# A change to a kernel

A Trainium2 kernel in raw Bass. Each change is traced through the code before it is run; then its result is given, and at the end why.

## The inputs

From the reference program:

~~~python
kernel_name = 'mk_xattn_ffn_d1_seqx_r4_9c85bd'
~~~

The reference program's inputs, by name, type and shape:

~~~text
x: float32 [8, 512, 256]
ctx_1024: float32 [8, 512, 256]
L0_xattn_Wq: float32 [256, 256]
L0_xattn_Wkv: float32 [256, 512]
L0_xattn_Wo: float32 [256, 256]
L0_xattn_rel_bias: float32 [32, 16]
L0_ffn_gate_weight: float32 [32, 256]
L0_ffn_e_score_correction_bias: float32 [32]
L0_ffn_experts_gate_up: float32 [32, 256, 256]
L0_ffn_experts_down: float32 [32, 256, 128]
L0_ffn_shared_gate_w: float32 [256, 256]
L0_ffn_shared_up_w: float32 [256, 256]
L0_ffn_shared_down_w: float32 [256, 256]
~~~

## The kernel

This version passes the check below. Parts that the changes do not touch are left out, as marked.

~~~python
import numpy as np
import concourse.bass as bass
import concourse.mybir as mybir
from contextlib import ExitStack
F32 = mybir.dt.float32
BF16 = mybir.dt.bfloat16
I32 = mybir.dt.int32
U32 = mybir.dt.uint32
ALU = mybir.AluOpType
ACT = mybir.ActivationFunctionType
X = mybir.AxisListType.X
P = 128
B, S, E = 8, 512, 256
H, D = 16, 16
TB = S // P
# ... lines 16 to 21 left out
def runs(pairs_):
    first = [i for i in pairs_ if i - 1 not in pairs_]
    last = [i for i in pairs_ if i + 1 not in pairs_]
    return [(2 * pairs_.index(i), 2 * i, 2 * (j - i + 1)) for i, j in zip(first, last)]
# ... lines 26 to 39 left out
CH = 2 * TB * 4
ON_POOL = [2 * (k // 8) + k % 2 in POOL_PAIRS for k in range(CH)]
NS = H * TB
NE, TOPK, NG, TOPG, SCALE = 32, 6, 8, 4, 2.5
# ... lines 44 to 49 left out
NY = TOPK * B * S
SENT = -1e30
class Count:
    def __init__(self, sem, per=1, ahead=2):
        self.sem, self.per, self.ahead = sem, per, ahead
    def value(self, n, part=None):
        return (n + self.ahead) * self.per + (self.per if part is None else part)
def stand_alone(eng, passed):
    eng.sem_inc(passed, 1)
def build(nc, a, out):
    ctx = ExitStack()
    counts = []
    def sem(name):
        return ctx.enter_context(nc.semaphore(name))
    def count(name, per=1, ahead=2):
        c = Count(sem(name), per, ahead)
        counts.append(c)
        return c
    def dram(name, shape, dt):
        return nc.dram_tensor(name, shape, dt, kind="Internal").ap()
    with ctx:
        sc = dict(
# ... lines 72 to 76 left out
            negmax=dram("negmax", [B, 3, NS, P], BF16),
# ... lines 78 to 83 left out
        c1, c2 = project_counts(count, sem), attend_counts(count, sem)
        c3, c4, c5 = route_counts(count, sem), expert_counts(count, sem), combine_counts(count, sem)
        with ExitStack() as held:
            ident = held.enter_context(nc.sbuf_tensor("ident", [P, P], F32))
            identb = held.enter_context(nc.sbuf_tensor("identb", [P, P], BF16))
# ... lines 89 to 96 left out
            project(nc, a, sc, counts, sem, c1, c2, passed, ident, identb, near, weights[:, 0:2 * TB * S], qs, ks)
            with nc.sbuf_tensor("acc", [P, B, TB, E], F32) as acc:
                attend(nc, a, sc, c2, c3, passed, ident, identb, near, nearb, qs, ks, tiles, weights, c4["weights"], spare, acc, ready)
                experts(nc, a, sc, c4, c5, passed, ident, tiles, weights, acc, ready)
                combine(nc, a, sc, c5, passed, ident, acc, weights, out)
class Tables:
    def __init__(self, es, nc, a, sc, sem, ident, identb, banks, small, diagonals, rest, parts):
        def sb(name, shape, dt=F32):
            return es.enter_context(nc.sbuf_tensor("tb_" + name, shape, dt))
        self.a, self.sc, self.ident, self.identb = a, sc, ident, identb
        self.loaded, self.dve, self.pe, self.act, self.out = (sem("tb_" + n) for n in ("loaded", "dve", "pe", "act", "out"))
        self.rel, self.relmax, self.relT = sb("rel", [H, BUCKETS]), sb("relmax", [H, 1]), sb("relT", [BUCKETS, H])
        self.oh_diag, self.oh_far = sb("oh_diag", [BUCKETS, DIAG]), sb("oh_far", [BUCKETS, TB * S])
        self.ediag, self.krows32 = sb("ediag", [H, DIAG]), sb("krows32", [KS - ROW_MAX, S])
        self.krows16 = sb("krows16", [KS - ROW_MAX, S], BF16)
# ... lines 112 to 114 left out
    def load(self, sp):
        for dst, src in ((self.ident, "eye"), (self.rel, "rel_bias"), (self.oh_diag, "onehot_diag"), (self.oh_far, "onehot_far"),
# ... lines 117 to 128 left out
    def less_max(self, v):
        dve = self.dve
        v.wait_ge(self.loaded, 80)
        v.tensor_copy(self.identb[:, :], self.ident[:, :]).then_inc(dve, 1)
# ... lines 133 to 137 left out
    def split_far(self, v):
        dve, fparts, frest = self.dve, self.fparts, self.frest
        v.wait_ge(self.pe, 3)
        for k in range(TB):
            at = slice(k * S, (k + 1) * S)
            v.tensor_copy(fparts[:, 0, at], self.pf[k]).then_inc(dve, 1)
        v.wait_ge(dve, 4 + TB)
        for k in range(TB):
            at = slice(k * S, (k + 1) * S)
# ... lines 147 to 154 left out
    def diagonals_out(self, s):
        s.wait_ge(self.pe, 2)
        s.copy(self.ediag[:, :], self.pd).then_inc(self.act, 1)
    def products(self, t):
        t.wait_ge(self.dve, 3)
        t.transpose(self.pt, self.frest[:, 0, 0:BUCKETS], self.ident[0:H, 0:H]).then_inc(self.pe, 1)
# ... lines 161 to 167 left out
def project_counts(count, sem):
    return dict(
        weights=sem("pr_weights"), near_in=sem("pr_near_in"), half=sem("pr_half"),
        x_in=[count(f"pr_x_in{u}", 16) for u in range(2)], c_in=[count(f"pr_c_in{u}", 16) for u in range(2)],
        parts_out=[count(f"pr_parts_out{u}", 16) for u in range(2)], v_out=[count(f"pr_v_out{u}", 16) for u in range(2)],
        stats=count("pr_stats", 8), rstd=count("pr_rstd", 2), xn=count("pr_xn", TB),
        tp=count("pr_tp", 2), xnT=count("pr_xnT", 2), mm=count("pr_mm", 4), part1=count("pr_part1", 4),
        rest=count("pr_rest", 4), part2=count("pr_part2", 4), part3=count("pr_part3", 4),
        vmm=count("pr_vmm", 2), v=count("pr_v", 2),
    )
def project(nc, a, sc, counts, sem, c, c2, passed, ident, identb, near, scratch, qs, ks):
    def pair(name, shape, dt=F32):
        return [es.enter_context(nc.sbuf_tensor(f"pr_{name}{u}", shape, dt)) for u in range(2)]
    with ExitStack() as es:
# ... lines 182 to 190 left out
        tables = Tables(es, nc, a, sc, sem, ident, identb, qk, tp[1], tp[0], scratch, ks[:, 1, :, :])
# ... lines 192 to 297 left out
        def _(s):
            def xnT_out(n, u):
                for i in range(EC):
                    s.wait_ge(c["tp"].sem, c["tp"].value(n, i + 1))
                    s.wait_ge(c["mm"].sem, c["mm"].value(n - 2, 2))
                    s.copy(xnT[u][:, i, :], tp[i][:, :]).then_inc(c["xnT"].sem, 1)
            def body(n, u, it, last):
                s.wait_ge(c["parts_out"][u].sem, c["parts_out"][u].value(it - 1))
                for w in range(4 + 1):
                    if w < 4:
                        s.wait_ge(c["mm"].sem, c["mm"].value(n, w + 1))
                        s.copy(parts[u][:, w, 0, :], qk[w][:, :]).then_inc(c["part1"].sem, 1)
                    if w >= 1:
                        s.wait_ge(c["rest"].sem, c["rest"].value(n, w))
                        s.copy(parts[u][:, w - 1, 1, :], rest[(w - 1) % 2][:, :]).then_inc(c["part2"].sem, 1)
                s.wait_ge(c["v_out"][u].sem, c["v_out"][u].value(it - 1))
                for i in range(2):
                    s.wait_ge(c["vmm"].sem, c["vmm"].value(n, i + 1))
                    s.copy(vt[u][:, :, 2 * i:2 * i + 2, :],
# ... lines 317 to 327 left out
        def _(t_):
            def transposes(n, u):
                for i in range(EC):
                    t_.wait_ge(c["xn"].sem, c["xn"].value(n))
                    t_.wait_ge(c["xnT"].sem, c["xnT"].value(n - 1, i + 1))
                    for t in range(TB):
                        last = t_.transpose(tp[i][:, t * P:(t + 1) * P], xn[u][:, t, i * P:(i + 1) * P], ident[:, :])
# ... lines 335 to 361 left out
            t_.wait_ge(tables.dve, FAR_READ)
            t_.wait_ge(c["weights"], 32)
            with t_.Fori(0, B // 2 - 1) as it:
                for u in range(2):
                    body(it * 2 + u, u, it, False)
            body(B - 2, 0, B // 2 - 1, False)
            body(B - 1, 1, B // 2 - 1, True)
def attend_counts(count, sem):
    return dict(
        once=sem("at_once"), rows=sem("at_rows"), raw_in=sem("at_raw_in"), near=sem("at_near"), near_rest=sem("at_near_rest"),
# ... lines 372 to 378 stand in the diff
    )
NH2 = NS // 2
CATCH_UP = 4
def score_tiles(k, first):
    if not first:
        return [(1, 2 * k), (1, 2 * k + 1)]
    if k < CATCH_UP:
        return [(0, NS - 4 * (CATCH_UP - k) + i) for i in range(4)]
# ... lines 387 to 393 stand in the diff
AT_O = [14, 20, 28]
RT_ADD, RT_STATS, RT_AGGR, RT_RSTD, RT_XN, RT_XT, RT_LG = (11, 13), (12, 14), 16, 16, 18, (22, 24), 26
# ... lines 396 to 405 stand in the diff
    heads = slice(H // 2 * half, H // 2 * (half + 1))
    for i, (qi, ki) in enumerate(TERMS):
        for k, dst, part in ((0, qs, qi), (1, ks, ki)):
            src = sc["parts"][bass.ds(n, 1), k, heads.start * D:heads.stop * D, part, :].rearrange("o (h d) s -> (o d) h s", d=D)
            sp.dma_start(dst[i * D:(i + 1) * D, odd, heads, :], src).then_inc(loaded[half].sem, 16)
def near_range(kb):
    lo, hi = kb * P + NEAR_LO, kb * P + NEAR_LO + NEAR_W
    return max(lo, 0), min(hi, S), max(lo, 0) - lo
def route_counts(count, sem):
    return dict(
        once=sem("rt_once"), init=sem("rt_init"), end=sem("rt_end"), pads=sem("rt_pads"), padrow=sem("rt_padrow"),
        tab=sem("rt_tab"), tiles=sem("rt_tiles"), dummy=sem("rt_dummy"), base_out=count("rt_base_out", 16),
        scat=[count(f"rt_scat{u}", 16 * TB * TOPK, 0) for u in range(2)],
        shift=count("rt_shift", 2), stats=count("rt_stats", 8), rstd=count("rt_rstd", 2), xn=count("rt_xn", TB), tp=count("rt_tp", 2),
        xT=count("rt_xT", 2), lg=count("rt_lg"), ex=count("rt_ex", 2), r=count("rt_r", R_STEPS),
        cnt=count("rt_cnt"), up=count("rt_up", 2), silu=count("rt_silu", 2), h=count("rt_h", 4),
        dn=count("rt_dn", 2), base=count("rt_base", 2),
# ... lines 423 to 428 left out
def attend(nc, a, sc, c, r, passed, ident, identb, near, nearb, qs, ks, tiles, weights, weights_in, spare, acc, ready):
    with ExitStack() as es:
        def sb(name, shape, dt=F32):
            return es.enter_context(nc.sbuf_tensor("at_" + name, shape, dt))
        def rt(name, shape, dt=F32):
            return es.enter_context(nc.sbuf_tensor("rt_" + name, shape, dt))
        def pair(name, shape, dt=F32):
            return [rt(f"{name}{u}", shape, dt) for u in range(2)]
        def ps(name, shape, dt=F32):
            return es.enter_context(nc.psum_tensor("at_" + name, shape, dt))
        wo = sb("wo", [P, EC, E])
        vt = sb("vt", [P, TB, H, VW])
        vc = spare[:, 0:TB * E].rearrange("p (g k w) -> p g k w", g=H // 4, k=TB)
        pr = [sb(f"pr{i}", [P, 2, S]) for i in range(4)]
        o_sb = [sb(f"o_sb{i}", [P, S]) for i in range(2)]
        raw = [b[:, :, :].rearrange("p j s -> p (j s)")[:, 0:2 * NEAR_W].rearrange("p (h w) -> p h w", h=2) for b in pr[0:len(PE_PAIRS)]]
        rc = sb("rc", [P, TB, 4])
# ... lines 446 to 452 stand in the diff
        before32, half = rt("before32", [P, P]), rt("half", [P, TB])
        rows, slots = pair("rows", [P, TB, ROWW]), pair("slots", [P, TB, TOPK], U32)
        pairs = [b[:, :, E:ROWW].rearrange("p t (e c) -> p t e c", c=2) for b in rows]
        rows_i = [b[:, :, :, 1].bitcast(I32) for b in pairs]
        xT = [acc[:, n, :, :].rearrange("p t (c q) -> p c t q", c=EC) for n in range(B)]
        nmean = rt("nmean", [P, TB])
        st, mv, var, rstd = rt("st", [P, TB, 6]), rt("mv", [P, TB, 2]), rt("var", [P, TB]), rt("rstd", [P, TB])
        ex, sig, sfc = rt("ex", [P, TB, NE]), rt("sig", [P, TB, NE]), rt("sfc", [P, TB, NE])
        gmax, gtop, gleft = rt("gmax", [P, TB, NG]), rt("gtop", [P, TB, 8]), rt("gleft", [P, TB, NG])
        cand, left, top = rt("cand", [P, TB, NE + 8]), rt("left", [P, TB, NE + 8]), rt("top", [P, TB, 8])
        selb, wgt = rt("selb", [P, TB + 1, NE], BF16), rt("wgt", [P, TB, NE + 1])
        wsum, winv = rt("wsum", [P, TB]), rt("winv", [P, TB])
        carry, key, ktop = rt("carry", [P, NE]), rt("key", [P, TB, NE]), rt("ktop", [P, TB, 8])
        first_row, nil = rt("first_row", [P, NE]), rt("nil", [P, NE])
        h = [pr[u] for u in range(2)]
        sg = [pr[2 + u][:, 0, :] for u in range(2)]
        padrow, padidx = rt("padrow", [P, ROWW]), rt("padidx", [P, NE], I32)
        held, ends, ntile, nti = rt("held", [P, NE]), rt("ends", [P, NE]), rt("ntile", [P, NE]), rt("nti", [P, NE], I32)
        index, ind, ind2 = rt("index", [P, 2]), rt("ind", [P, 2, NE]), rt("ind2", [P, 2, NE])
        ring = rt("ring", [P, YR])
        num, start, tab_i = rt("num", [P, 2]), rt("start", [P, 2]), rt("tab_i", [P, 3, 2], I32)
        sp_ = [ps(f"s{i}", [P, S]) for i in range(3)]
# ... lines 475 to 481 stand in the diff
        up, down = [(st_[0], st_[1]), (st_[2], sp_[0])], [b[:, :].rearrange("p (t e) -> p t e", e=E) for b in sp_[1:3]]
        block = es.enter_context(nc.Block())
        x_rows = a["x"].rearrange("(b t p) e -> b p t e", b=B, t=TB)
        pieces = [("up", 0, 0), ("up", 0, 1)]
        for n in range(1, B):
            pieces += [("up", n, 0), ("down", n - 1, 0), ("up", n, 1), ("down", n - 1, 1)]
        pieces += [("down", B - 1, 0), ("down", B - 1, 1)]
        def pad(eng, experts):
            with eng.Fori(experts.start // 4, experts.stop // 4) as e4:
                for e in range(4):
                    at = eng.value_load(padidx[0:1, bass.ds(e4 * 4 + e, 1)], min_val=0, max_val=PADS - P)
                    eng.dma_start(sc["slots"][bass.ds(at, P), :], padrow[:, :]).then_inc(r["pads"], 16)
# ... lines 494 to 500 stand in the diff
                sp.dma_start(qs[ROW_MAX:ROW_FAR, n % 2, H // 2 * i:H // 2 * (i + 1), :].rearrange("t h s -> t (h s)"),
                             sc["negmax"][n:n + 1, :, NH2 * i:NH2 * (i + 1)].rearrange("o t c q -> (o t) (c q)")).then_inc(c["nm_in"][i].sem, 16)
            def values_in(n):
                sp.dma_start(vc[:, :, :, :], sc["v"][n]).then_inc(c["v_in"].sem, 16)
            def residual(n):
                sp.wait_ge(c["x1_out"].sem, c["x1_out"].value(n - 2))
                sp.wait_ge(r["xn"].sem, r["xn"].value(n - 2))
                sp.dma_start(x1[n % 2][:, :, :], x_rows[n]).then_inc(c["res"].sem, 16)
            def store(n):
                sp.wait_ge(c["x1"].sem, c["x1"].value(n))
# ... lines 511 to 518 left out
            for dst_, src in ((gate, a["gateT"].rearrange("(c p) e -> p c e", p=P)), (wsh, a["shared"]), (wsd, a["shared_dn"]),
                              (ebias, a["ebias"].to_broadcast([P, NE])),
                              (regions, a["regions"]), (before32, a["before"])):
                sp.dma_start(dst_[tuple(slice(None) for _ in dst_.shape)], src).then_inc(r["once"], 16)
            for n in range(B):
# ... lines 524 to 533 left out
                if n + 2 < B:
                    sp.wait_ge(c["st"].sem, c["st"].value(n, CH))
# ... lines 536 to 540 left out
            for i in range(B):
                part = slice(i * (NE // B * WE), (i + 1) * (NE // B * WE))
# ... lines 543 to 548 left out
            sp.wait_ge(r["end"], T_LAST)
            sp.dma_start(sc["tiletab"].rearrange("w p c -> p w c"), tab_i[:, :, :]).then_inc(r["tab"], 16)
            pad(sp, range(NE // 2))
            sp.wait_ge(r["tab"], 16)
            sp.dma_start(tiles[:, :, :], sc["tiletab"].rearrange("w p c -> (w p c)").rearrange("(o w i) -> o w i", o=1, w=3)).then_inc(r["tiles"], 16)
            pad(sp, range(NE // 2, NE))
            sp.wait_ge(c["x1_out"].sem, c["x1_out"].value(B - 1))
            sp.wait_ge(r["tiles"], 16)
            sp.wait_ge(r["dummy"], 16)
            sp.wait_ge(r["pads"], 16 * NE)
        @block.vector
        def _(v):
# ... lines 561 to 581 stand in the diff
                v.wait_ge(c["on"].sem, c["on"].value(n, g))
                v.reciprocal(rc[:, :, :], heads[:, :, :, D]).then_inc(c["rc"].sem, 1)
                v.wait_ge(c["rc"].sem, c["rc"].value(n, g + 1))
                v.wait_ge(c["onp"].sem, c["onp"].value(n - 1))
                v.tensor_tensor(on[:, :, 4 * g * D:4 * (g + 1) * D].rearrange("p t (h d) -> p t h d", d=D), heads[:, :, :, 0:D],
                                rc[:, :, :].rearrange("p t (h o) -> p t h o", o=1).to_broadcast([P, TB, 4, D]), ALU.mult).then_inc(c["on"].sem, 1)
            def add_residual(n, i):
                v.wait_ge(c["wo"].sem, c["wo"].value(n, i + 1))
                if i == 0:
                    v.wait_ge(c["res"].sem, c["res"].value(n))
                half_ = x1[n % 2][:, 2 * i:2 * i + 2, :]
                v.tensor_add(half_, mp[:, :, :].rearrange("p a b -> p (a b)").rearrange("p (t e) -> p t e", e=E), half_).then_inc(c["x1"].sem, 1)
# ... lines 594 to 611 left out
            def choose(b):
# ... lines 613 to 645 left out
                step(lambda: v.memset(top[:, :, TOPK:8], SENT))
# ... lines 647 to 658 left out
                assert done[0] == R_CHOSEN, done
# ... lines 660 to 662 left out
                step(*[lambda t=t: v.tensor_tensor_scan(rows_i[u][:, t, :], m_sel[:, t * NE:(t + 1) * NE], first_row[:, :],
                                                        float(b * S * TOPK + t * TOPK), ALU.add, ALU.add) for t in range(TB)])
# ... lines 665 to 667 left out
                assert done[0] == R_COUNTED, done
# ... lines 669 to 671 left out
                step(lambda: v.tensor_scalar(slots[u][:, :, :], ktop[:, :, 0:TOPK], -1.0, None, ALU.add))
                assert done[0] == R_STEPS, done
            def tables():
# ... lines 675 to 690 left out
                step(lambda: v.tensor_tensor(ind[:, :, :], i3(index[:, :]), e3(ends[:, :]), ALU.is_ge))
# ... lines 692 to 696 left out
                step(lambda: v.tensor_sub(start[:, :], index[:, :], start[:, :]))
                step(lambda: v.tensor_scalar(start[:, :], start[:, :], float(P), None, ALU.mult))
                step(lambda: v.scalar_tensor_tensor(start[:, :], num[:, :], float(REG), start[:, :], ALU.mult, ALU.add))
                step(lambda: v.tensor_scalar(tab_i[:, 0, :], start[:, :], float(PADS), None, ALU.min))
                step(lambda: v.tensor_scalar(ready[:, :], ring[:, :], ends[:, NE - 1:NE], None, ALU.add))
                step(lambda: v.tensor_scalar(ready[:, :], ready[:, :], 3, None, ALU.logical_shift_right))
                step(lambda: v.tensor_scalar(ready[:, :], ready[:, :], 1.0, 16.0, ALU.max, ALU.mult))
                assert done[0] == T_LAST and YR == 8
            choices = {}
            def choosing(b, steps):
                if b not in choices:
                    choices[b] = choose(b)
                for _ in range(steps):
                    next(choices[b], None)
# ... lines 711 to 718 stand in the diff
                        for ahead, j in score_tiles(k, first):
# ... lines 720 to 727 stand in the diff
                        if k in RT_ADD:
                            add_residual(n - 1, RT_ADD.index(k))
                        if k in RT_STATS:
                            at = 2 * RT_STATS.index(k)
                            stats(n - 1, range(at, at + 2))
                        if k == RT_AGGR:
                            aggregate(n - 1)
                        if k in RT_CHOOSE:
                            choosing(n - 1, RT_CHOOSE[k])
                    if n >= 2:
                        if k in RT_CHOOSE_ON:
# ... lines 739 to 741 left out
            def tail():
                for k in range(len(pieces) + 1):
# ... lines 744 to 749 left out
                    if k in TAIL_WO:
                        add_residual(B - 1, TAIL_WO.index(k))
                    if k == TAIL_STATS:
                        stats(B - 1, range(2))
                        stats(B - 1, range(2, TB))
                        aggregate(B - 1)
                    if k in TAIL_CHOOSE:
                        choosing(B - 1, min(TAIL_CHOOSE_STEPS, 14 - TAIL_CHOOSE_STEPS * TAIL_CHOOSE.index(k)))
                    if k == TAIL_COUNT_LAST:
                        choosing(B - 1, 4)
                        tables()
                    if k >= 1:
                        what, b, i = pieces[k - 1]
                        if what == "up":
# ... lines 764 to 771 stand in the diff
            v.tensor_copy(before[:, :], before32[:, :]).then_inc(r["init"], 1)
            v.tensor_scalar(carry[:, :], regions[:, :], 1.0, None, ALU.add).then_inc(r["init"], 1)
            v.wait_ge(r["init"], 13)
            for n in range(B):
                batch(n)
            tail()
        @block.scalar
        def _(s):
            def exp(n, k):
                s.wait_ge(c["pv"].sem, c["pv"].value(n, (k - 4) // 2 + 1))
# ... lines 782 to 784 left out
                    s.activation(pr[k % 4][:, j, :], st_[m % 3][:, :], ACT.Exp).then_inc(c["ex"].sem, 1)
            def o_out(n, g):
                s.wait_ge(c["pv"].sem, c["pv"].value(n, 4 * g + 4))
                s.wait_ge(c["op"].sem, c["op"].value(n, g - 1))
                s.copy(o_sb[g % 2][:, :], op[:, :]).then_inc(c["o"].sem, 1)
            def v_out(n, g):
                if g == 0:
                    s.wait_ge(c["v_in"].sem, c["v_in"].value(n))
                s.copy(vt[:, :, 4 * g:4 * g + 4, 0:D], vc[:, g, :, :].rearrange("p k (h d) -> p k h d", d=D)).then_inc(c["v"].sem, 1)
            def onT_out(n, i):
# ... lines 795 to 804 stand in the diff
                    if b >= 2:
                        s.wait_ge(r["scat"][b % 2].sem, r["scat"][b % 2].value(b // 2 - 1))
                s.activation(rows[b % 2][:, t, 0:E], x1[b % 2][:, t, :], ACT.Identity, bias=nmean[:, t:t + 1],
                             scale=rstd[:, t:t + 1]).then_inc(r["xn"].sem, 1)
            def xT_out(b, i):
                s.wait_ge(r["tp"].sem, r["tp"].value(b, i + 1))
                s.copy(xT[b][:, i, :, :], mp[:, :, :]).then_inc(r["xT"].sem, 1)
            def logits_exp(b):
                s.wait_ge(r["lg"].sem, r["lg"].value(b))
                s.wait_ge(r["r"].sem, r["r"].value(b - 1, 1))
# ... lines 815 to 821 left out
            def shared_out(b, i):
                s.wait_ge(r["dn"].sem, r["dn"].value(b, i + 1))
                s.copy(acc[:, b, 2 * i:2 * i + 2, :], down[i]).then_inc(r["base"].sem, 1)
            def batch(n):
                first, last = n == 0, n == B - 1
                for k in range(CH):
                    if not first:
                        if k == 2:
                            o_out(n - 1, 3)
                            v_out(n, 3)
                        if k - 1 in (AT_ON0, AT_ON1):
                            onT_out(n - 1, (AT_ON0, AT_ON1).index(k - 1))
                        if RT_XN < k <= RT_XN + TB:
                            normalise(n - 1, k - 1 - RT_XN)
                        if k - 1 in RT_XT:
                            xT_out(n - 1, RT_XT.index(k - 1))
                        if k - 1 == RT_LG:
                            logits_exp(n - 1)
                    if k in (10, 18, 26):
# ... lines 841 to 850 stand in the diff
                for k in range(len(pieces)):
                    if k in TAIL_ON:
                        onT_out(B - 1, TAIL_ON.index(k))
                    if k == TAIL_XN:
                        for t in range(TB):
                            normalise(B - 1, t)
                    if k in TAIL_XT:
                        xT_out(B - 1, TAIL_XT.index(k))
                    if k == TAIL_LG:
                        logits_exp(B - 1)
# ... lines 861 to 865 left out
            def near_part(p):
                for i in range(len(PE_PAIRS)):
                    if p:
                        s.wait_ge(c["near_rest"], (p - 1) * len(PE_PAIRS) + i + 1)
                    s.copy(nearb[:, p, 2 * i:2 * i + 2, :], raw[i]).then_inc(c["near"], 1)
            s.wait_ge(c["raw_in"], 16 * len(PE_PAIRS))
            near_part(0)
            for h_ in range(0, HP, 2):
                s.activation(near[:, h_:h_ + 2, :], near[:, h_:h_ + 2, :], ACT.Exp).then_inc(c["near"], 1)
            near_part(1)
            s.wait_ge(c["v_ones"], 2)
# ... lines 877 to 883 stand in the diff
        @block.gpsimd
        def _(g_):
            def near_bias(n, k):
                g, kb, two = k // 8, k // 2 % TB, k % 2
                lo, hi, at = near_range(kb)
                h_ = 2 * POOL_PAIRS.index(2 * g + two)
                g_.wait_ge(c["ex"].sem, c["ex"].value(n, 2 * k + 2))
                g_.tensor_tensor(pr[k % 4][:, :, lo:hi], pr[k % 4][:, :, lo:hi], near[:, h_:h_ + 2, at:at + hi - lo],
                                 ALU.mult).then_inc(c["mul"].sem, 1)
            def norm(b):
# ... lines 894 to 903 left out
            def scatter(b, i):
                t, j = i // TOPK, i % TOPK
                if i == 0:
                    g_.wait_ge(r["r"].sem, r["r"].value(b))
                    stand_alone(g_, passed)
                g_.indirect_dma_start(sc["slots"], bass.IndirectOffsetOnAxis(ap=slots[b % 2][:, t, j:j + 1], axis=0),
                                      rows[b % 2][:, t, :], None).then_inc(r["scat"][b % 2].sem, 16)
# ... lines 911 to 927 left out
            g_.iota(first_row[:, 0:1], [[0, 1]], base=-1, channel_multiplier=TB * TOPK, allow_small_or_imprecise_dtypes=True).then_inc(init, 1)
            g_.iota(index[:, :], [[1, 2]], base=0, channel_multiplier=2, allow_small_or_imprecise_dtypes=True).then_inc(init, 1)
            g_.iota(ring[:, :], [[-1, YR]], base=YR - 1, channel_multiplier=0, allow_small_or_imprecise_dtypes=True).then_inc(init, 1)
            g_.wait_ge(init, 11)
            near_rest(1)
            g_.memset(padrow[:, E:ROWW].rearrange("p (e c) -> p e c", c=2)[:, :, 1].bitcast(I32), 1 << 20).then_inc(r["padrow"], 1)
            g_.wait_ge(c["near"], NEAR_DONE)
            for n in range(B):
                for k in range(CH):
                    if ON_POOL[k]:
# ... lines 938 to 947 stand in the diff
                if i == 6:
                    norm(B - 1)
                scatter(B - 2, i)
            for i in range(TB * TOPK):
                scatter(B - 1, i)
            for u in range(2):
                g_.wait_ge(r["scat"][u].sem, r["scat"][u].value(B // 2 - 1))
        @block.tensor
        def _(t):
            def scores(n, j):
                h_, qb = j // TB, j % TB
                if j == 0 or j >= 3:
                    t.wait_ge(c["mx"].sem, c["mx"].value(n, max(j - 2, 0)))
                if j in (0, NH2):
                    stack = c["stack"][j // NH2]
                    t.wait_ge(stack.sem, stack.value(n))
                t.matmul(sp_[j % 3][:, :], qs[0:KQ, n % 2, h_, qb * P:(qb + 1) * P], ks[0:KQ, n % 2, h_, :], start=True, stop=True).then_inc(c["s"].sem, 1)
            def chunk(n, k, between):
                g, kb, two = k // 8, k // 2 % TB, k % 2
                if k in (0, CH // 2):
                    nm_in = c["nm_in"][k // (CH // 2)]
                    t.wait_ge(nm_in.sem, nm_in.value(n))
                for j in range(2):
# ... lines 971 to 978 left out
                    if not ON_POOL[k]:
                        lo, hi, at = near_range(kb)
                        for p in range(3):
                            last = t.matmul(st_[m % 3][:, lo:hi], identb[:, :], nearb[:, p, 2 * PE_PAIRS.index(2 * g + two) + j, at:at + hi - lo],
# ... lines 983 to 998 left out
            def o_back(n, g, misc_free):
                t.wait_ge(c["o"].sem, c["o"].value(n, g + 1))
                misc_free()
                for q in range(TB):
                    last = t.transpose(mp[:, q, :], o_sb[g % 2][:, q * P:(q + 1) * P], ident[:, :])
                last.then_inc(c["op"].sem, 1)
            def on_back(n, i):
# ... lines 1006 to 1009 left out
                for q in range(TB):
                    last = t.transpose(mp[:, q, :], on[:, q, i * P:(i + 1) * P], ident[:, :])
                last.then_inc(c["onp"].sem, 1)
            def project_out(n, i):
                if i == 0:
                    t.wait_ge(c["onT"].sem, c["onT"].value(n))
                else:
                    t.wait_ge(c["x1"].sem, c["x1"].value(n, 1))
                out = mp[:, :, :].rearrange("p a b -> p (a b)")
                for q in range(2):
                    for i2 in range(EC):
                        last = t.matmul(out[:, q * E:(q + 1) * E], onT[:, i2, (2 * i + q) * P:(2 * i + q + 1) * P], wo[:, i2, :],
# ... lines 1022 to 1033 stand in the diff
                    misc_free()
                else:
                    t.wait_ge(r["xT"].sem, r["xT"].value(b, 1))
                for q in range(TB):
                    last = t.transpose(mp[:, q, :], rows[b % 2][:, q, i * P:(i + 1) * P], ident[:, :])
                last.then_inc(r["tp"].sem, 1)
            def logits(b):
                t.wait_ge(r["xT"].sem, r["xT"].value(b))
                for q in range(TB):
                    for i in range(EC):
                        last = t.matmul(m_lg[:, q, :], xT[b][:, i, q, :], gate[:, i, :], start=(i == 0), stop=(i == EC - 1))
                last.then_inc(r["lg"].sem, 1)
            def count(b, misc_free):
                t.wait_ge(r["r"].sem, r["r"].value(b, R_SELECTED))
                misc_free()
                t.matmul(m_sel, identb[:, :], selb[:, 0:TB, :], start=True, stop=True)
                t.matmul(m_cnt, before[:, :], selb[:, :, :], start=True, stop=False)
                for q in range(TB):
                    last = t.matmul(m_cnt[:, q + 1:TB + 1, :], ones[:, :], selb[:, q:q + 1, :].to_broadcast([P, TB - q, NE]),
                                    start=False, stop=(q == TB - 1))
                last.then_inc(r["cnt"].sem, 1)
# ... lines 1055 to 1068 left out
            def batch(n):
                first, last = n == 0, n == B - 1
                def counted():
                    t.wait_ge(r["r"].sem, r["r"].value(n - 2, R_COUNTED))
                for k in range(CH):
                    todo = [] if last else score_tiles(k, first)
                    def one():
                        if todo:
                            ahead, j = todo.pop(0)
                            scores(n + ahead, j)
                    chunk(n, k, one)
                    one()
                    if k == 1 and not first:
                        values(n - 1, CH // 2 - 1)
                    if k % 2 and k >= 3:
                        values(n, (k - 3) // 2)
# ... lines 1085 to 1091 stand in the diff
                            o_back(n - 1, 3, lambda: (t.wait_ge(c["nmT"].sem, c["nmT"].value(n)),
                                                      t.wait_ge(c["on"].sem, c["on"].value(n - 1, 3))))
                        if k in (AT_ON0, AT_ON1):
                            on_back(n - 1, (AT_ON0, AT_ON1).index(k))
                        if k in (AT_WO0, AT_WO1):
                            project_out(n - 1, (AT_WO0, AT_WO1).index(k))
                        if k in RT_XT:
                            rows_back(n - 1, RT_XT.index(k), lambda: t.wait_ge(c["on"].sem, c["on"].value(n, 2)))
                        if k == RT_LG:
                            logits(n - 1)
                    if n >= 2 and k == RT_COUNT:
                        count(n - 2, lambda: t.wait_ge(c["on"].sem, c["on"].value(n, 1)))
                    if k == AT_MAX_BACK and not last:
                        maxima_back(n + 1, 0, counted if n >= 2 else lambda: t.wait_ge(c["on"].sem, c["on"].value(n, 1)))
                    if k in AT_O:
                        g = AT_O.index(k)
                        def read():
                            if g == 0 and first:
                                t.wait_ge(c["nmT"].sem, c["nmT"].value(n))
# ... lines 1111 to 1117 stand in the diff
                                t.wait_ge(c["on"].sem, c["on"].value(n, g))
                            else:
                                t.wait_ge(r["ex"].sem, r["ex"].value(n - 1))
                        o_back(n, g, read)
            def tail():
                values(B - 1, CH // 2 - 1)
                t.wait_ge(c["ex"].sem, c["ex"].value(B - 1))
                t.wait_ge(c["mx"].sem, c["mx"].value(B - 1))
                for k in range(len(pieces)):
                    if k == TAIL_O:
                        o_back(B - 1, 3, lambda: t.wait_ge(c["on"].sem, c["on"].value(B - 1, 3)))
                    if k in TAIL_ON:
                        on_back(B - 1, TAIL_ON.index(k))
                    if k == TAIL_COUNT:
                        count(B - 2, lambda: t.wait_ge(c["onT"].sem, c["onT"].value(B - 1)))
                    if k in TAIL_WO:
                        if k == TAIL_WO[0]:
                            t.wait_ge(r["r"].sem, r["r"].value(B - 2, R_COUNTED))
                        project_out(B - 1, TAIL_WO.index(k))
                    if k in TAIL_XT:
                        rows_back(B - 1, TAIL_XT.index(k), lambda: t.wait_ge(c["x1"].sem, c["x1"].value(B - 1)))
                    if k == TAIL_LG:
                        logits(B - 1)
                    if k == TAIL_COUNT_LAST:
                        count(B - 1, lambda: t.wait_ge(r["ex"].sem, r["ex"].value(B - 1)))
# ... lines 1143 to 1147 left out
            for j in range(NH2):
# ... lines 1149 to 1152 left out
            maxima_back(0, 0, lambda: None)
            for j in range(NH2, NS - 4 * CATCH_UP):
# ... lines 1155 to 1162 left out
def expert_counts(count, sem):
    def each(name, per=1, ahead=2, ring=2):
        return [count(f"ex_{name}{u}", per, ahead) for u in range(ring)]
# ... lines 1166 to 1170 left out
def result_rows(sc):
    return sc["y"].rearrange("(n p t j) e -> n p t (j e)", t=TB, j=TOPK, p=P)
def result_buffers(weights):
    return [weights[:, u * TB * TOPK * E:(u + 1) * TB * TOPK * E].rearrange("p (t j e) -> p t j e", t=TB, j=TOPK) for u in range(CR)]
def load_results(sp, sc, c, y, n):
    for k, tiles in zip(c["y_in"][n % CR], (slice(0, TB // 2), slice(TB // 2, TB))):
        sp.dma_start(y[n % CR][:, tiles, :, :].rearrange("p t j e -> p t (j e)"), result_rows(sc)[n, :, tiles]).then_inc(k.sem, 16)
def experts(nc, a, sc, c, c5, passed, ident, tiles, weights, acc, ready):
    with ExitStack() as es:
        def ring(k, name, shape, dt=F32):
            return [es.enter_context(nc.sbuf_tensor(f"ex_{name}{u}", shape, dt)) for u in range(k)]
        def banks(name):
            return [es.enter_context(nc.psum_tensor(f"ex_{name}{u}", [P, 512], F32)) for u in range(2)]
# ... lines 1184 to 1213 left out
        def _(sp):
# ... lines 1215 to 1218 left out
            def body(u, it, at, first, last):
                if first and u < B:
# ... lines 1221 to 1232 left out
        def _(g):
            def body(u, it, at, first, last):
# ... lines 1235 to 1242 left out
        def _(s):
            def hT_out(v, at, first):
                s.wait_ge(step("ht", v).sem, at("ht", v))
                if not (first and v < 2):
                    s.wait_ge(step("dn", v - 2).sem, at("dn", v - 2))
                s.copy(hT[v % 2][:, :], hp[v % 2][:, 0:P]).then_inc(step("hT", v).sem, 1)
            def xT_out(v, at):
                s.wait_ge(step("tp", v).sem, at("tp", v))
                s.copy(xT[v % 2][:, :, :], tp_[v % 2]).then_inc(step("xT", v).sem, 1)
            def body(u, it, at, first, last):
# ... lines 1253 to 1256 left out
                if u or not first:
                    hT_out(u - 1, at, first)
# ... lines 1259 to 1263 left out
        def _(v):
# ... lines 1265 to 1276 left out
            def body(u, it, at, first, last):
                w = u - 2
                choice(it * U + u, u, at, not first)
                v.wait_ge(step("silu", u).sem, at("silu", u))
                v.tensor_tensor(h[u % 2][:, :], sg[u % 2][:, :], up_[u % 2][:, 1, :], ALU.mult).then_inc(step("h", u).sem, 1)
                if w >= 0 or not first:
                    weigh(w, at, not first or w >= YR)
                if last:
                    part = slice(u % 2 * TB // 2, (u % 2 + 1) * TB // 2)
# ... lines 1286 to 1291 left out
        def _(t):
            def x_back(v, at):
                t.wait_ge(step("x_in", v).sem, at("x_in", v))
                for i in range(EC):
                    last = t.transpose(tp_[v % 2][:, i, :], x[v % U][:, i * P:(i + 1) * P], ident[:, :])
# ... lines 1297 to 1299 left out
            def down(v, at, w, first):
                t.wait_ge(step("hT", v).sem, at("hT", v))
                if not (first and v < 2):
# ... lines 1303 to 1306 left out
            def h_back(v, at):
                t.wait_ge(step("h", v).sem, at("h", v))
                t.transpose(hp[v % 2][:, 0:P], h[v % 2][:, :], ident[:, :]).then_inc(step("ht", v).sem, 1)
            def body(u, it, at, first, last):
# ... lines 1311 to 1318 left out
                if u or not first:
                    h_back(u - 1, at)
                if u >= 2 or not first:
                    if u < 2:
                        held[u - 2] = weights_of(it * U + (u - 2))
                    down(u - 2, at, held[u - 2], first)
# ... lines 1325 to 1335 left out
def combine_counts(count, sem):
    return dict(y_in=[[count(f"co_y_in{u}{i}", 16) for i in range(2)] for u in range(CR)], out=sem("co_out"),
                add=count("co_add", ADDS), rest=count("co_rest", 2))
ADDS = CV + 2
def combine(nc, a, sc, c, passed, ident, acc, weights, out):
    U = CR
    with ExitStack() as es:
# ... lines 1343 to 1359 left out
        def _(v):
            for n in range(B):
# ... lines 1362 to 1368 left out
                for half in range(2):
                    at = slice(half * TB // 2, (half + 1) * TB // 2)
# ... lines 1371 to 1373 left out
        def _(t):
            for n in range(B):
# ... lines 1376 to 1379 left out
                for half in range(2):
                    for j in range(CV, TOPK):
                        mm = t.matmul(rest[n % 2][half][:, :], ident[:, :], y[n % U][:, 2 * half:2 * half + 2, j, :], start=(j == CV), stop=(j == TOPK - 1))
                    mm.then_inc(c["rest"].sem, 1)
def shape_constants():
# ... lines 1385 to 1393 left out
    return dict(
        eye=np.eye(P, dtype=np.float32), onehot_diag=onehot_diag, onehot_far=onehot_far, krows=krows,
        before=np.triu(np.ones((P, P), np.float32), 1),
        regions=np.broadcast_to(np.arange(NE, dtype=np.float32)[None, :] * REG, (P, NE)).copy(),
# ... lines 1398 to 1424 left out
~~~

## The check

Each version is built for the chip and then run in the instruction-level simulator with its race detector on. The run must end, and the outputs must be finite and agree with the reference within bounds. A version can fail by a data race, a semaphore race, a deadlock, NaN or inf, wrong values, a read of memory that it has not written, or a refusal by the build. The simulator fills memory that was never written with NaN and refuses most reads of bytes that still belong to an earlier tile.

## Change 1, to the kernel above

~~~diff
--- before.py
+++ after.py
@@ -372,7 +372,7 @@
         stack=[count(f"at_stack{i}", 16 * 2 * len(TERMS)) for i in range(2)], res=count("at_res", 16), x1_out=count("at_x1_out", 16),
         nm_out=[count(f"at_nm_out{i}", 16) for i in range(2)], nm_in=[count(f"at_nm_in{i}", 16) for i in range(2)],
         v_in=count("at_v_in", 16), v=count("at_v", H // 4), v_ones=sem("at_v_ones"),
-        s=count("at_s", NS), mx=count("at_mx", NS, 3), nm=count("at_nm", 10), nmp=count("at_nmp", 2), nmT=count("at_nmT", 2),
+        s=count("at_s", NS), mx=count("at_mx", NS, 3), nmp=count("at_nmp", 2), nmT=count("at_nmT", 8),
         st=count("at_st", 2 * CH), ex=count("at_ex", 2 * CH), mul=count("at_mul", sum(ON_POOL)), pv=count("at_pv", CH // 2),
         o=count("at_o", 4), op=count("at_op", 4), rc=count("at_rc", 4), on=count("at_on", 4),
         onp=count("at_onp", EC), onT=count("at_onT", EC), wo=count("at_wo", 2), x1=count("at_x1", 2),
@@ -387,7 +387,7 @@
     if k < CH // 2:
         return [(1, j) for j in range(*(NH2 * (k + i - CATCH_UP) // (CH // 2 - CATCH_UP) for i in range(2)))]
     return [(1, 2 * k), (1, 2 * k + 1)]
-AT_MAX, AT_MAX_BACK = CH // 2 - 1, CH // 2 + 2
+AT_MAX_BACK = CH // 2 + 2
 def second_half_at(first):
     return (CATCH_UP, CATCH_UP + 1, CATCH_UP + 2) if first else (0, 2, 3)
 AT_O_LAST, AT_ON0, AT_ON1, AT_WO0, AT_WO1 = 4, 6, 8, 10, 12
@@ -396,10 +396,7 @@
 RT_CHOOSE = {28: 1, 30: 1, 31: 1}
 RT_CHOOSE_ON = {1: 2, 2: 1, 3: 1, 4: 2, 6: 1, 7: 1, 8: 2, 9: 1}
 RT_COUNT, RT_KEYS, RT_SCATTER = 16, (18, 19), 20
-RT_SCATTERS = [k for k in range(RT_SCATTER, CH) if k not in (23, 27)]
-RT_FIRST = len(RT_SCATTERS)
-RT_SCATTERS_ON = [k for k in range(17) if k not in (3, 8, 13)]
-assert RT_FIRST + len(RT_SCATTERS_ON) == TB * TOPK
+RT_FIRST = CH - RT_SCATTER
 TAIL_O, TAIL_ON, TAIL_COUNT, TAIL_WO, TAIL_STATS, TAIL_XN, TAIL_XT, TAIL_LG = 1, (3, 4), 5, (6, 7), 8, 10, (11, 12), 13
 TAIL_CHOOSE_ON, TAIL_CHOOSE, TAIL_CHOOSE_STEPS, TAIL_COUNT_LAST = {0: 4, 1: 3, 2: 2, 3: 2}, range(14, 18), 4, 18
 def load_stacks(sp, sc, qs, ks, loaded, n, odd, half):
@@ -446,7 +443,7 @@
         on = spare[:, TB * E:2 * TB * E].rearrange("p (t e) -> p t e", e=E)
         onT = sb("onT", [P, EC, S])
         x1 = [sb(f"x1_{u}", [P, TB, E]) for u in range(2)]
-        nm, nmr, nmb, nmT = sb("nm", [P, NS]), sb("nmr", [P, 2, NS]), sb("nmb", [P, 3, NS], BF16), sb("nmT", [NH2, 2, 3, P], BF16)
+        nm, nmT = sb("nm", [P, NS]), sb("nmT", [NH2, 2, 3, P], BF16)
         gate, wsh, wsd = rt("gate", [P, EC, NE]), rt("wsh", [P, EC, 2 * SI]), rt("wsd", [P, SI // P, E])
         ebias, regions = rt("ebias", [P, NE]), rt("regions", [P, NE])
         before, ones = rt("before", [P, P], BF16), rt("ones", [P, P], BF16)
@@ -475,7 +472,6 @@
         st_ = [ps(f"st{i}", [P, S]) for i in range(3)]
         op = ps("o", [P, S])
         mp = ps("m", [P, TB, P])
-        mpb = mp[:, :, :].rearrange("p a b -> p (a b)").bitcast(BF16)
         flat_m = mp[:, :, :].rearrange("p a b -> p (a b)")
         m_lg, m_cnt = flat_m[:, 0:TB * NE].rearrange("p (t e) -> p t e", e=NE), flat_m[:, 0:(TB + 1) * NE].rearrange("p (t e) -> p t e", e=NE)
         m_sel = flat_m[:, 2 * P:3 * P]
@@ -494,7 +490,7 @@
         @block.sync
         def _(sp):
             def maxima(n, i):
-                sp.wait_ge(c["nmT"].sem, c["nmT"].value(n, i + 1))
+                sp.wait_ge(c["nmT"].sem, c["nmT"].value(n, 4 * (i + 1)))
                 sp.dma_start(sc["negmax"][n:n + 1, :, NH2 * i:NH2 * (i + 1)].rearrange("o t c q -> (o c) t q"),
                              nmT[:, i, :, :]).then_inc(c["nm_out"][i].sem, 16)
                 sp.wait_ge(c["nm_out"][i].sem, c["nm_out"][i].value(n))
@@ -561,21 +557,19 @@
             def row_max(n, j):
                 v.wait_ge(c["s"].sem, c["s"].value(n, j + 1))
                 if j == 0:
-                    v.wait_ge(c["nm"].sem, c["nm"].value(n - 1))
+                    v.wait_ge(c["nmp"].sem, c["nmp"].value(n - 1))
                 v.reduce_max(nm[:, j:j + 1], sp_[j % 3][:, :], X, negate=True).then_inc(c["mx"].sem, 1)
             def split_max(n, i):
-                k, at = c["nm"], slice(NH2 * i, NH2 * (i + 1))
-                v.wait_ge(c["mx"].sem, c["mx"].value(n, NH2 * (i + 1)))
-                v.wait_ge(c["nmp"].sem, c["nmp"].value(n - 1, i + 1))
-                v.tensor_copy(nmb[:, 0, at], nm[:, at]).then_inc(k.sem, 1)
-                v.wait_ge(k.sem, k.value(n, 5 * i + 1))
-                v.tensor_sub(nmr[:, 0, at], nm[:, at], nmb[:, 0, at]).then_inc(k.sem, 1)
-                v.wait_ge(k.sem, k.value(n, 5 * i + 2))
-                v.tensor_copy(nmb[:, 1, at], nmr[:, 0, at]).then_inc(k.sem, 1)
-                v.wait_ge(k.sem, k.value(n, 5 * i + 3))
-                v.tensor_sub(nmr[:, 1, at], nmr[:, 0, at], nmb[:, 1, at]).then_inc(k.sem, 1)
-                v.wait_ge(k.sem, k.value(n, 5 * i + 4))
-                v.tensor_copy(nmb[:, 2, at], nmr[:, 1, at]).then_inc(k.sem, 1)
+                k, whole, left_ = c["nmT"], mp[0:NH2, 0, :], mp[0:NH2, 1, :]
+                v.wait_ge(c["nmp"].sem, c["nmp"].value(n, i + 1))
+                v.wait_ge(c["nm_out"][i].sem, c["nm_out"][i].value(n - 1))
+                v.tensor_copy(nmT[:, i, 0, :], whole).then_inc(k.sem, 1)
+                v.wait_ge(k.sem, k.value(n, 4 * i + 1))
+                v.tensor_sub(left_, whole, nmT[:, i, 0, :]).then_inc(k.sem, 1)
+                v.wait_ge(k.sem, k.value(n, 4 * i + 2))
+                v.tensor_copy(nmT[:, i, 1, :], left_).then_inc(k.sem, 1)
+                v.wait_ge(k.sem, k.value(n, 4 * i + 3))
+                v.tensor_sub(nmT[:, i, 2, :], left_, nmT[:, i, 1, :]).then_inc(k.sem, 1)
             def divide(n, g):
                 v.wait_ge(c["op"].sem, c["op"].value(n, g + 1))
                 heads = mp[:, :, :].rearrange("p t (h w) -> p t h w", w=VW)
@@ -711,8 +705,10 @@
             def batch(n):
                 first, last = n == 0, n == B - 1
                 for k in range(CH):
-                    if k == second_half_at(first)[0]:
+                    if k == second_half_at(first)[2]:
                         split_max(n, 1)
+                    if not last and k == AT_MAX_BACK + 1:
+                        split_max(n + 1, 0)
                     if n >= 2 and k == RT_COUNT + 1:
                         choosing(n - 2, 2)
                     if not last:
@@ -720,8 +716,6 @@
                             row_max(n + ahead, j)
                     if k - 1 in AT_O:
                         divide(n, AT_O.index(k - 1))
-                    if not last and k == AT_MAX:
-                        split_max(n + 1, 0)
                     if n >= 1:
                         if k == AT_O_LAST + 1:
                             divide(n - 1, 3)
@@ -764,8 +758,9 @@
                             gate_hidden(b, i)
             for j in range(NH2):
                 row_max(0, j)
-            split_max(0, 0)
             for j in range(NH2, NS - 4 * CATCH_UP):
+                if j == NH2 + 2:
+                    split_max(0, 0)
                 row_max(0, j)
             v.wait_ge(r["init"], 11)
             v.wait_ge(r["once"], 6 * 16)
@@ -795,10 +790,6 @@
                 s.wait_ge(c["onp"].sem, c["onp"].value(n, i + 1))
                 s.wait_ge(c["wo"].sem, c["wo"].value(n - 1))
                 s.copy(onT[:, i, :], mp[:, :, :].rearrange("p a b -> p (a b)")).then_inc(c["onT"].sem, 1)
-            def nmT_out(n, i):
-                s.wait_ge(c["nmp"].sem, c["nmp"].value(n, i + 1))
-                s.wait_ge(c["nm_out"][i].sem, c["nm_out"][i].value(n - 1))
-                s.copy(nmT[:, i, :, :].rearrange("c t q -> c (t q)"), mpb[0:NH2, 0:3 * P]).then_inc(c["nmT"].sem, 1)
             def normalise(b, t):
                 if t == 0:
                     s.wait_ge(r["shift"].sem, r["shift"].value(b))
@@ -841,10 +832,6 @@
                         o_out(n, (10, 18, 26).index(k))
                         if not last:
                             v_out(n + 1, (10, 18, 26).index(k))
-                    if k == second_half_at(first)[2]:
-                        nmT_out(n, 1)
-                    if not last and k == AT_MAX_BACK + 1:
-                        nmT_out(n + 1, 0)
                     exp(n, k)
             def tail():
                 o_out(B - 1, 3)
@@ -877,7 +864,6 @@
             for g in range(4):
                 v_out(0, g)
             near_part(2)
-            nmT_out(0, 0)
             for n in range(B):
                 batch(n)
             tail()
@@ -938,10 +924,10 @@
                         near_bias(n, k)
                     if n >= 1 and k == RT_RSTD:
                         norm(n - 1)
-                    if n >= 3 and k in RT_SCATTERS_ON:
-                        scatter(n - 3, RT_FIRST + RT_SCATTERS_ON.index(k))
-                    if n >= 2 and k in RT_SCATTERS:
-                        scatter(n - 2, RT_SCATTERS.index(k))
+                    if n >= 3 and k < TB * TOPK - RT_FIRST:
+                        scatter(n - 3, RT_FIRST + k)
+                    if n >= 2 and k >= RT_SCATTER:
+                        scatter(n - 2, k - RT_SCATTER)
             for i in range(RT_FIRST, TB * TOPK):
                 scatter(B - 3, i)
             for i in range(TB * TOPK):
@@ -1022,12 +1008,10 @@
                                         start=(i2 == 0), stop=(i2 == EC - 1))
                 last.then_inc(c["wo"].sem, 1)
             def maxima_back(n, i, misc_free):
-                t.wait_ge(c["nm"].sem, c["nm"].value(n, 5 * (i + 1)))
+                t.wait_ge(c["mx"].sem, c["mx"].value(n, NH2 * (i + 1)))
                 misc_free()
                 stand_alone(t, passed)
-                for p in range(3):
-                    last = t.transpose(mpb[0:NH2, p * P:(p + 1) * P], nmb[:, p, NH2 * i:NH2 * (i + 1)], identb[:, :])
-                last.then_inc(c["nmp"].sem, 1)
+                t.transpose(mp[0:NH2, 0, :], nm[:, NH2 * i:NH2 * (i + 1)], ident[:, :]).then_inc(c["nmp"].sem, 1)
             def rows_back(b, i, misc_free):
                 if i == 0:
                     t.wait_ge(r["xn"].sem, r["xn"].value(b))
@@ -1085,7 +1069,7 @@
                     while todo:
                         one()
                     if k == second_half_at(first)[1]:
-                        maxima_back(n, 1, lambda: t.wait_ge(c["nmT"].sem, c["nmT"].value(n, 1)) if first else
+                        maxima_back(n, 1, lambda: t.wait_ge(c["nmT"].sem, c["nmT"].value(n, 4)) if first else
                                     t.wait_ge(c["on"].sem, c["on"].value(n - 1, 3)))
                     if not first:
                         if k == AT_O_LAST:
@@ -1111,7 +1095,7 @@
                             elif g == 0:
                                 t.wait_ge(c["x1"].sem, c["x1"].value(n - 1))
                             elif g == 1 and not last:
-                                t.wait_ge(c["nmT"].sem, c["nmT"].value(n + 1, 1))
+                                t.wait_ge(c["nmT"].sem, c["nmT"].value(n + 1, 4))
                             elif g == 1:
                                 counted()
                             elif first:
~~~

### Trace

1. The diff, in order.
- `attend_counts`: `nm` is removed, `nmp` stays at 2 per batch, and `nmT` goes from 2 to 8.
- Constants: `AT_MAX` is removed. The scatter lists become `RT_FIRST = CH - RT_SCATTER`.
- SBUF: `nmr` and `nmb` are dropped. `nm` [128, 64] F32 and `nmT` [32, 2, 3, 128] BF16 remain.
- PSUM: the `mpb` view is dropped.
- Sync: `maxima` waits for `nmT` at 4 * (i + 1).
- Vector: `row_max` at j == 0 waits on `nmp` instead of `nm`. `split_max` now reads `mp` and writes `nmT` and `mp`.
- Vector placement: the second half moves to `second_half_at(first)[2]`, the next batch's first half to `AT_MAX_BACK + 1`, and batch 0's first half to j == NH2 + 2.
- Scalar: `nmT_out` and its three calls are removed.
- Pool: the scatter schedule changes.
- Tensor: `maxima_back` waits on `mx` and makes one F32 transpose. Two `nmT` waits become part 4.

2. Counting rule. `value(n, part) = (n + ahead) * per + part`, so batch 0 starts from `ahead * per`. With `nmp` at 2 per batch, the start is 4, the first transpose gives 5 and the second gives 6. `nmp.value(0)` is 6. With `nmT` at 8 per batch, value(0, 4) is 20 and value(0) is 24. Four increments per half make 8 per batch, which agrees.

3. Are the new vector operands legal? NS = 16 * 4 = 64 and NH2 = 32. `whole` is `mp[0:32, 0, :]` and `left_` is `mp[0:32, 1, :]`, both F32. Each `tensor_sub` takes one PSUM input and one SBUF input (`nmT`). The Trainium skill's PSUM page allows at most one PSUM tensor input and 4-byte writes to PSUM, and both conditions hold. All operands start at partition 0. The transpose reads `nm[:, 32 columns]` with the F32 `ident` and writes [32, 128] F32, all of one dtype.

4. Are the split values right? Part 0 is bf16(m), part 1 is bf16(m - p0), and part 2 is the remainder minus p1, rounded to bf16 at the write. The removed code computed the same three values before transposing. Each step waits for the one before: 4i+1, 4i+2, 4i+3. The values match.

5. Can the tensor engine overwrite `mp` too early? `maxima_back(0, 1)` waits for `nmT.value(0, 4)`, after the fourth operation's last read of `left_`. The o_back calls that follow a `split_max` in the use of `mp` wait for `nmT.value(n)` = all 8, or `nmT.value(n + 1, 4)`. Each covers the last vector access to `mp`, so these close. `nmT` itself is rewritten only after `nm_out.value(n - 1)`, a wait that moved from scalar to vector.

6. Scatter counts. RT_FIRST = 32 - 20 = 12. `k - RT_SCATTER` gives i = 0..11 at k = 20..31, and `RT_FIRST + k` for k < 12 gives 12..23. All 24 are issued once, in order, and the drain loop starts at 12. This closes.

7. Prologue. `maxima_back(0, 0)` waits for `mx` part 32, supplied by `row_max(0, 31)`. The vector engine runs row_max 32 and 33, then `split_max(0, 0)`, which waits for `nmp` 5. The first transpose supplies it, and no later maximum is needed for that. `row_max(0, 0)` waits for `nmp.value(-1)` = 4, the starting value. The prologue finishes.

8. Does the new wait of `row_max` at j == 0 have a supplier that can run? The line is `v.wait_ge(c["nmp"].sem, c["nmp"].value(n - 1))`. For n = 1 it needs `nmp` = 6, so the second transpose of batch 0 must have completed. That transpose is `maxima_back(0, 1)`, issued on the tensor engine at `k == second_half_at(first)[1]`. With first true the tuple is (4, 5, 6), so it is issued at k = 5.

9. Batch 0 on the vector engine by hand. `score_tiles(k, True)` gives (0, 48..51) at k = 0, and so on to (0, 60..63) at k = 3. At k = 4 the range is 32*0//12 = 0 to 32*1//12 = 2, so j = 0, 1 of batch 1. At k = 5 it is 2 to 32*2//12 = 5, so j = 2, 3, 4. The vector engine therefore reaches `row_max(1, 0)` at k = 4 and stops there until `nmp` is 6.

10. Batch 0 on the tensor engine. At k = 4 it issues scores(1, 0) and scores(1, 1). At k = 5, `chunk(n, k, one)`, `one()` and `while todo: one()` issue scores(1, 2), scores(1, 3) and scores(1, 4). Only after that loop comes the test for `maxima_back(n, 1, ...)`. Inside `scores`, j >= 3 waits for `mx.value(n, max(j - 2, 0))`. For scores(1, 3) that is `mx.value(1, 1)` = 4*64 + 1 = 257.

11. Who raises `mx` to 257? The counter starts at 192, and the 64 maxima of batch 0 bring it to 256. The 257th increment is on `row_max(1, 0)`, which sits behind the wait for `nmp` 6. The counter `nmp` stands at 5, and its sixth step is behind scores(1, 3) on the tensor queue. So vector waits for tensor and tensor waits for vector.

12. Could another line break the cycle? `nmp` is raised in `maxima_back` only, and `mx` in `row_max` only. The three-bank ring `sp_[j % 3]` lets only j = 0, 1, 2 run ahead, and the transpose comes after j = 4. In the old text `row_max(1, 0)` waited for `nm.value(0)`, raised by the vector engine's own `split_max(0, 1)` at k = 4, before that row maximum. No tensor step stood in between. The left-out part of `chunk` can add waits but cannot move the transpose ahead of the todo loop.

13. A later batch, as a comparison. With first false the tuple is (0, 2, 3). `row_max(n + 1, 0)` falls at k = 0 and scores(n + 1, 3) at k = 1, while the transpose falls at k = 2. The same circle would form there, but batch 0 meets it first.

14. Weighing. Operand legality, bank reuse, values and scatter counts all close. The cycle of steps 9 to 12 follows from queue order and fixed counts alone, so it holds on every schedule. Both queues should stop at k = 4 and k = 5 of batch 0, before any output is complete. The forecast is a deadlock.

Verdict before the run: it deadlocks (chance of passing: 3 in 100).

### Result

The version deadlocked.

~~~text
DeadlockException: Deadlock detected!
simulate(): machine quiescent with 24 timeline(s) still parked — deadlock:
  core 0 I-1071: parked on SemWait { wait: SyncWait { sync_type: semaphore, id: 143, ant_name: Some("at_nmT"), wait_mode: sem_ge_imm, wait_value: Some(24), wait_reg: None }, receive_overhead_ns: 0 }
  core 0 I-1693: parked on SemWait { wait: SyncWait { sync_type: semaphore, id: 142, ant_name: Some("at_nmp"), wait_mode: sem_ge_imm, wait_value: Some(6), wait_reg: None }, receive_overhead_ns: 7 }
  core 0 I-3767: parked on SemWait { wait: SyncWait { sync_type: semaphore, id: 147, ant_name: Some("at_pv"), wait_mode: sem_ge_imm, wait_value: Some(34), wait_reg: None }, receive_overhead_ns: 4 }
  core 0 I-5427: parked on SemWait { wait: SyncWait { sync_type: semaphore, id: 145, ant_name: Some("at_ex"), wait_mode: sem_ge_imm, wait_value: Some(142), wait_reg: None }, receive_overhead_ns: 35 }
[cut]
~~~

## Trying a fix

Step 11 found this: `at_nmp` at 6 is `row_max(1, 0)` waiting for the second transpose. The first half needs only the prologue transpose; column `NH2` is the first that needs the second, so split the wait. The message is cut before any `at_mx` line.

~~~diff
--- before.py
+++ after.py
@@ -557,6 +557,6 @@
             def row_max(n, j):
                 v.wait_ge(c["s"].sem, c["s"].value(n, j + 1))
-                if j == 0:
-                    v.wait_ge(c["nmp"].sem, c["nmp"].value(n - 1))
+                if j in (0, NH2):
+                    v.wait_ge(c["nmp"].sem, c["nmp"].value(n - 1, j // NH2 + 1))
                 v.reduce_max(nm[:, j:j + 1], sp_[j % 3][:, :], X, negate=True).then_inc(c["mx"].sem, 1)
             def split_max(n, i):
~~~

`row_max(1, 0)` now needs `nmp` 5, raised in the prologue; `row_max(1, 32)` needs 6, raised at k = 5 of batch 0, well before k = 16. Later batches transpose at k = 2. Each half of `nm` stays guarded until its own transpose has read it, and no count changes. What remains is a fault the deadlock hid, in the moved scatters, the `nm_out` wait now on vector, or left-out lines. Chance of passing: 88 in 100.

The patched version passed the check.

The run confirms that no deadlock is left and that the outputs agree; the patched version was not run on a chip. The patch cures the fault: each half of `nm` still waits for the transpose that reads it. Vector takes one more wait per batch, at j = 32, on a transpose issued much earlier. Nothing of the change is given up, and no other printed place needs mending. The other hunks passed together, and none was tested alone.

## Why change 1 failed

The code decides: a wait's only supplier must not stand behind that wait. For an SBUF buffer like `nm`, a reuse wait needs to cover only the accesses to the bytes about to be overwritten; asking for more closes a circle where the extra increment stands behind the wait, as it did here. Before the change, `row_max` waited for `nm`, raised by vector's own earlier `split_max`, so no tensor step stood in between.

A chip would likely hang too (not run); the Trainium skill's page on debugging hangs lists unsatisfiable semaphore waits as a cause.

The trace in hindsight. Steps 9 to 11 decided it, and they hold. The message confirms vector's wait; tensor's wait on `mx` is not in its printed part, so that half rests on the code. The starting counts in steps 2 and 11 follow `value`; the initialising lines are left out. Step 12 allowed for the left-out part of `chunk`, and the results do not contradict it. The circle of step 13 for later batches is absent from the patched version: there `row_max(n + 1, 0)` needs only `value(n, 1)`, raised before batch n begins.

To carry over. When a buffer's reader moves to another engine and the reuse wait moves to that engine's count, find where the last increment that the wait needs is issued. Check that nothing ahead of it on that queue needs, directly or through another engine, the result of the waiting instruction or of one queued behind it.
